# A change to a kernel

A Trainium2 kernel in Tile for eight cores. Each change is traced through the code before it is run; then its result is given, and at the end why.

## The inputs

From the reference program:

~~~python
kernel_name = 'mk_macaron_d1_jaxref_r2_fcdcc5'
_drawn_inputs = setup_float32
def setup_float32(seed: int=0):
    np.random.seed(seed)
    _w = jnp.asarray
    def _L0_attn_setup():
        import jax, jax.numpy as jnp
        import numpy as np
        import math
        B, T, D, H = (2, 1024, 512, 16)
        DH = D // H
        def _rope_tensor(t, dh):
            pos = jnp.arange(t, dtype=jnp.float32)
            angles = pos[:, None] / 10000.0 ** (jnp.arange(0, dh, 2, dtype=jnp.float32) / dh)
            rope = jnp.stack([jnp.cos(angles), jnp.sin(angles)], axis=-1).reshape(t, dh)
            return rope
        def _rotate(x):
            return jnp.stack([-x[..., 1::2], x[..., 0::2]], axis=-1).reshape(x.shape)
        key = jax.random.key(0)
        k1, k2, k3 = jax.random.split(key, 3)
        x = jax.random.normal(k1, (B, T, D), dtype=jnp.float32)
        Wqkv = jax.random.normal(k2, (3 * D, D), dtype=jnp.float32) * 0.02
        bqkv = jnp.zeros((3 * D,), dtype=jnp.float32)
        Wproj = jax.random.normal(k3, (D, D), dtype=jnp.float32) * 0.02
        bproj = jnp.zeros((D,), dtype=jnp.float32)
        return {'x': x, 'Wqkv': Wqkv, 'bqkv': bqkv, 'Wproj': Wproj, 'bproj': bproj}
    _L0_attn_in = _L0_attn_setup()
    def _L0_ffn_setup():
        import jax, jax.numpy as jnp
        import numpy as np
        D_MODEL = 512
        M = 64
        INNER = 16
        key = jax.random.key(0)
        ks = jax.random.split(key, 9)
        def init(k, shape, fan_in):
            bound = 1.0 / np.sqrt(fan_in)
            return jax.random.uniform(k, shape, jnp.float32, -bound, bound)
        x = jax.random.normal(ks[0], (16, 2048, D_MODEL), dtype=jnp.float32)
        Win = init(ks[1], (D_MODEL, M), D_MODEL)
        bin_ = init(ks[2], (M,), D_MODEL)
        W1 = init(ks[3], (M, INNER), 1)
        b1 = init(ks[4], (M, INNER), 1)
        W2 = init(ks[5], (M, INNER), INNER)
        b2 = init(ks[6], (M,), INNER)
        Wout = init(ks[7], (M, D_MODEL), M)
        bout = init(ks[8], (D_MODEL,), M)
        return {'x': x, 'Win': Win, 'bin_': bin_, 'W1': W1, 'b1': b1, 'W2': W2, 'b2': b2, 'Wout': Wout, 'bout': bout}
    _L0_ffn_in = _L0_ffn_setup()
    _d = {'L0_attn_x': _L0_attn_in['x'], 'L0_attn_Wqkv': _L0_attn_in['Wqkv'], 'L0_attn_bqkv': _L0_attn_in['bqkv'], 'L0_attn_Wproj': _L0_attn_in['Wproj'], 'L0_attn_bproj': _L0_attn_in['bproj'], 'L0_ffn_Win': _L0_ffn_in['Win'], 'L0_ffn_bin_': _L0_ffn_in['bin_'], 'L0_ffn_W1': _L0_ffn_in['W1'], 'L0_ffn_b1': _L0_ffn_in['b1'], 'L0_ffn_W2': _L0_ffn_in['W2'], 'L0_ffn_b2': _L0_ffn_in['b2'], 'L0_ffn_Wout': _L0_ffn_in['Wout'], 'L0_ffn_bout': _L0_ffn_in['bout']}
    _x0 = _d['L0_attn_x']
    _d['L0_attn_x'] = jax.random.normal(jax.random.fold_in(jax.random.key(0), 1), (4, 2048, 512), dtype=_x0.dtype)
    del _x0
    return _d
def setup_float32(seed=0):
    import zlib
    import numpy as np
    out = dict(_drawn_inputs(seed))
    spreads = {'L0_attn_bqkv': (0.0, 0.1), 'L0_attn_bproj': (0.0, 0.1)}
    factors = {'L0_ffn_bin_': 8.0}
    for name, (base, spread) in spreads.items():
        noise = np.random.default_rng([zlib.crc32(name.encode()), seed]).standard_normal(out[name].shape)
        drawn = base * np.exp(spread * noise) if base else spread * noise
        out[name] = jnp.asarray(drawn.astype(out[name].dtype))
    for name, factor in factors.items():
        out[name] = (out[name] * factor).astype(out[name].dtype)
    return out
def setup_inputs():
    return {k: jnp.asarray(v).astype(jnp.bfloat16) for k, v in setup_float32(0).items()}
~~~

## The kernel

This version passes the check below.

~~~python
import ml_dtypes
import numpy as np
from concourse import mybir
from concourse.libnrt import (
    TRN2_NUM_CORES_PER_NODE,
    PhysicalAddress,
    get_dma_mask_from_physical,
    logical_to_physical_core_id,
)
F32 = mybir.dt.float32
BF16 = mybir.dt.bfloat16
ACT = mybir.ActivationFunctionType
OP = mybir.AluOpType
POOL = mybir.EngineType.Pool
D = 512
H = 16
DH = 32
NG = 4
NQ = 4
CW = 256
LT = 1024
VW = 33
S_BUFS = 3
W_BUFS = 1
LOW = 2.0 ** -60
LEAD = 5
def input_shard_spec():
    return {"L0_attn_x": (("core_a", "core_b"), None, None)}
def _tables():
    d = np.arange(DH)
    c = np.arange(LT)
    rope = np.zeros((2, 128, 2, LT), np.float32)
    mask = np.zeros((2, 128, 2, 64), np.float32)
    i = np.arange(64)
    for r in range(2):
        t = 128 * (c // 64) + 64 * r + c % 64
        ang = t[None, :] / 10000.0 ** ((d - d % 2)[:, None] / DH)
        tab = np.where((d % 2)[:, None] == 0, np.cos(ang), np.sin(ang))
        rope[r, :, 0] = np.tile(tab, (4, 1))
        rope[r, :, 1] = np.tile(1.0 - tab, (4, 1))
        own = (i[:, None] <= i[None, :]).astype(np.float32)
        other = np.full((64, 64), float(r))
        mask[r, 0:64, 0], mask[r, 64:128, 0] = other, own
        mask[r, 0:64, 1], mask[r, 64:128, 1] = own, other
    rot = np.zeros((128, 128), np.float32)
    for k in range(0, 128, 2):
        rot[k + 1, k] = -1.0
        rot[k, k + 1] = 1.0
    ones = np.zeros((128, 128), np.float32)
    ones[0] = 1.0
    const = np.stack([np.eye(128, dtype=np.float32), rot, ones], 1)
    causal = np.zeros((2, 128, 2, 4, 128), np.float32)
    for r in range(2):
        for j in range(2):
            query = (256 * j + 128 * (np.arange(128) // 64) + 64 * r + np.arange(128) % 64)
            for m in range(4):
                halves = (r, 1 - r) if m % 2 == 0 else (1 - r, r)
                key = np.concatenate([128 * m + 64 * w + i for w in halves])
                causal[r, :, j, m] = np.where(key[None] <= query[:, None], 0.0, -3e38)
    return (x.astype(ml_dtypes.bfloat16) for x in (rope, mask, const, causal))
def kernel(tc, ins, outs):
    nc = tc.nc
    ins = {k: v[tuple(slice(None) for _ in v.shape)] for k, v in ins.items()}
    x_in = ins["L0_attn_x"]
    out = outs[0][:, :, :]
    rope_np, mask_np, const_np, causal_np = _tables()
    rope_d = nc.inline_tensor(rope_np, name="rope_tab")
    mask_d = nc.inline_tensor(mask_np, name="mask_tab")
    causal_d = nc.inline_tensor(causal_np, name="causal_tab")
    const_d = nc.inline_tensor(const_np, name="const_tab")
    nc.scalar.preload_act_table_set("natural_log_exp_and_others")
    from contextlib import ExitStack
    with ExitStack() as es:
        cp = es.enter_context(tc.sbuf_pool(name="cp", bufs=1))
        wp = es.enter_context(tc.sbuf_pool(name="wp", bufs=2))
        early_stack = ExitStack()
        ep = early_stack.enter_context(tc.sbuf_pool(name="ep", bufs=1))
        ps_e = early_stack.enter_context(tc.psum_pool(name="ps_e", bufs=8))
        krecv = [cp.tile([128, NG, CW], BF16, name=f"krecv{q}") for q in range(NQ)]
        vE = [cp.tile([128, 2, H * VW], BF16, name=f"vE{q}") for q in range(NQ)]
        vO = [cp.tile([128, 2, H * VW], BF16, name=f"vO{q}") for q in range(NQ)]
        recv = [
            nc.dram_tensor(f"recv{q}", [4, 512, D], BF16)[:, :, :] for q in range(NQ)
        ]
        again = [
            nc.dram_tensor(f"again{q}", [4, 512, D], BF16)[:, :, :] for q in range(NQ)
        ]
        bads = cp.tile([128, 8, 32], BF16, name="bads")
        shared = [t[:] for t in (*krecv, *vE, *vO)] + recv + again + [bads[:]]
        cc = es.enter_context(
            tc.collective(
                replica_groups=[list(range(8))], shared_outs=shared, sems=2 * NQ + 3
            )
        )
        pid = nc.sync.partition_id()
        r = pid % 2
        const = cp.tile([128, 3, 128], BF16, name="const")
        ident, rotp, onesrow = const[:, 0, :], const[:, 1, :], const[:, 2, :]
        xv = x_in[0].rearrange("(n a w i) d -> w a i n d", n=2 * NQ, a=2, w=2, i=64)
        xall = cp.tile([128, NQ, 2, D], BF16, name="xall")
        xt = [xall[:, q] for q in range(NQ)]
        win = cp.tile([128, 4, 128], BF16, name="win")
        w1 = cp.tile([64, 16], BF16, name="w1")
        w2r = cp.tile([8, 128], BF16, name="w2r")
        brow = ep.tile([1, 1792], BF16, name="brow")
        exw = cp.tile([128, 8 * 128], BF16, name="exw")
        gw = cp.tile([128, 8, 128], BF16, name="gw")
        wout = cp.tile([128, D], BF16, name="wout")
        bprow = cp.tile([128, D], BF16, name="bprow")
        wq_sb = ep.tile([128, 12, D], BF16, name="wq_sb")
        wpr_sb = ep.tile([128, 4, D], BF16, name="wpr_sb")
        rope = cp.tile([128, 2, LT], BF16, name="rope")
        mask = cp.tile([128, 2, 64], BF16, name="mask")
        eps = cp.tile([128, 1], F32, name="eps")
        def load_x(lo, hi):
            for a in range(2):
                nc.sync.dma_start(
                    out=xall[64 * a : 64 * a + 64].rearrange("p q j d -> p (q j) d")[
                        :, 2 * lo : 2 * hi
                    ],
                    in_=xv[bass_ds(r, 1), a, :, 2 * lo : 2 * hi].rearrange(
                        "w i n d -> (w i) n d"
                    ),
                )
        nc.vector.memset(wout[:], 0.0)
        nc.vector.memset(brow[:, 1536:1792], 0.0)
        nc.vector.memset(brow[:, 1600:1601], 1.0)
        nc.vector.memset(brow[:, 1728:1729], 1.0)
        nc.vector.memset(exw[:], 0.0)
        nc.vector.memset(gw[:], 0.0)
        nc.vector.memset(win[:, :, 64:128], 0.0)
        nc.vector.memset(eps[:], 1e-5)
        nc.vector.memset(bprow[:], 0.0)
        load_x(0, 1)
        nc.scalar.dma_start(out=const[:], in_=const_d[:, :, :])
        nc.scalar.dma_start(
            out=win[:, :, 0:64],
            in_=ins["L0_ffn_Win"].rearrange("(k p) m -> p k m", p=128),
        )
        nc.gpsimd.dma_start(out=w1[:], in_=ins["L0_ffn_W1"])
        nc.gpsimd.dma_start(
            out=w2r[:], in_=ins["L0_ffn_W2"].flatten().rearrange("(k p) -> k p", p=128)
        )
        nc.gpsimd.dma_start(out=brow[:, 1536:1600], in_=ins["L0_ffn_bin_"].unsqueeze(0))
        nc.gpsimd.dma_start(out=brow[:, 1664:1728], in_=ins["L0_ffn_b2"].unsqueeze(0))
        nc.scalar.dma_start(out=wout[0:64, :], in_=ins["L0_ffn_Wout"])
        nc.scalar.dma_start(out=wout[64:65, :], in_=ins["L0_ffn_bout"].unsqueeze(0))
        wqv = ins["L0_attn_Wqkv"].rearrange("(k p) d -> p k d", p=128)
        load_x(1, 2)
        nc.sync.dma_start(out=wq_sb[:, 0:6], in_=wqv[:, 0:6])
        nc.sync.dma_start(
            out=brow[:, 0:1536].rearrange("o (c n d) -> o c n d", c=3, d=DH),
            in_=ins["L0_attn_bqkv"].rearrange("(n c d) -> c n d", c=3, d=DH).unsqueeze(0),
        )
        nc.sync.dma_start(out=wq_sb[:, 6:12], in_=wqv[:, 6:12])
        nc.sync.dma_start(
            out=rope[:], in_=rope_d[bass_ds(r, 1)].rearrange("w p k c -> (w p) k c")
        )
        nc.sync.dma_start(
            out=mask[:], in_=mask_d[bass_ds(r, 1)].rearrange("w p k c -> (w p) k c")
        )
        load_x(2, NQ)
        nc.sync.dma_start(
            out=wpr_sb[:], in_=ins["L0_attn_Wproj"].rearrange("(k p) d -> p k d", p=128)
        )
        nc.sync.dma_start(out=bprow[0:1, :], in_=ins["L0_attn_bproj"].unsqueeze(0))
        causal = cp.tile([128, 2, 512], BF16, name="causal")
        nc.sync.dma_start(
            out=causal[:],
            in_=causal_d[bass_ds(r, 1)].rearrange("w p j m c -> (w p) j (m c)"),
        )
        nc.gpsimd.affine_select(
            exw[0:64, :].rearrange("p (m i) -> p m i", i=16),
            w1[:].unsqueeze(1).broadcast_to([64, 64, 16]),
            pattern=[[-1, 64], [0, 16]],
            compare_op=OP.is_equal,
            fill=0.0,
            base=0,
            channel_multiplier=1,
        )
        nc.gpsimd.dma_start(
            out=exw[64:65, :], in_=ins["L0_ffn_b1"].flatten().unsqueeze(0)
        )
        early = [True]
        flip = [0]
        late = {}
        def bank(dt=F32):
            n = 512 if dt == F32 else 1024
            if not late:
                return ps_e.tile([128, n], dt, name="wk")[:]
            if early[0]:
                return late["s"].tile([128, 2 * n], dt, name="sc")[:, 0:n]
            return late["p"].tile([128, n], dt, name="wk")[:]
        def evac(dst, src):
            if early[0]:
                flip[0] += 1
            if early[0] and flip[0] % 2:
                nc.scalar.copy(dst, src)
            else:
                nc.vector.tensor_copy(dst, src)
        bias_f = cp.tile([128, 2], F32, name="bias_f")
        bias_s, bias_g = bias_f[:, 0:1], bias_f[:, 1:2]
        w2c = cp.tile([128, 8], BF16, name="w2c")
        bqk = cp.tile([128, 2, NG], F32, name="bqk")
        bv = cp.tile([128, H, DH], BF16, name="bv")
        wt = cp.tile([128, 3, 4, D], BF16, name="wt")
        wpt = cp.tile([128, 4, D], BF16, name="wpt")
        def small_weights():
            pb = bank()
            for k in range(2):
                nc.tensor.matmul(
                    pb[:, k : k + 1], lhsT=brow[:, 1536 + 128 * k : 1664 + 128 * k],
                    rhs=onesrow[0:1, 0:1], start=True, stop=True, skip_group_check=True,
                )
            nc.vector.tensor_copy(bias_f[:], pb[:, 0:2])
            w2p = ps_e.tile([128, 1024], BF16, name="wk")
            nc.tensor.transpose(w2p[:, 0:8], w2r[:], ident[0:8, 0:8])
            nc.vector.tensor_copy(w2c[:], w2p[:, 0:8])
            nc.gpsimd.affine_select(
                gw[:, :, 0:64],
                w2c[:].unsqueeze(2).broadcast_to([128, 8, 64]),
                pattern=[[128, 8], [-16, 64]],
                compare_op=OP.is_ge,
                fill=0.0,
                base=0,
                channel_multiplier=1,
            )
            nc.gpsimd.affine_select(
                gw[:, :, 0:64],
                gw[:, :, 0:64],
                pattern=[[-128, 8], [16, 64]],
                compare_op=OP.is_ge,
                fill=0.0,
                base=15,
                channel_multiplier=-1,
            )
            yield True
            nc.vector.tensor_scalar(wout[:], wout[:], 0.5, None, op0=OP.mult)
            yield True
        def biases():
            pb = bank()
            for k in range(8):
                nc.tensor.matmul(
                    pb[:, k : k + 1], lhsT=brow[:, 128 * k : 128 * k + 128],
                    rhs=onesrow[0:1, 0:1], start=True, stop=True, skip_group_check=True,
                )
            nc.vector.tensor_copy(bqk[:].rearrange("p c g -> p (c g)"), pb[:, 0:8])
            yield True
            pb = bank()
            nc.tensor.matmul(
                pb[:, 0:512], lhsT=onesrow[0:1, :], rhs=brow[:, 1024:1536],
                start=True, stop=True,
            )
            nc.scalar.copy(bv[:].rearrange("p h d -> p (h d)"), pb[:, 0:512])
            yield True
        def transpose_weights():
            for g in range(NG):
                for kd in range(4):
                    p = bank(BF16)
                    for e in range(3):
                        nc.tensor.transpose(
                            p[:, 128 * e : 128 * e + 128],
                            wq_sb[:, 3 * g + e, 128 * kd : 128 * kd + 128],
                            ident,
                        )
                    nc.scalar.copy(
                        wt[:, :, kd, 128 * g : 128 * g + 128].rearrange(
                            "p c (h d) -> p h c d", h=4
                        ),
                        p[:, 0:384].rearrange("p (h c d) -> p h c d", h=4, c=3),
                    )
                    yield True
        def transpose_wproj():
            for kd in range(4):
                p = bank(BF16)
                for k in range(4):
                    nc.tensor.transpose(
                        p[:, 128 * k : 128 * k + 128],
                        wpr_sb[:, k, 128 * kd : 128 * kd + 128],
                        ident,
                    )
                evac(wpt[:, kd, :], p[:, 0:512])
                yield True
        def stats(src):
            st = wp.tile([128, 2, 6], F32, name="st")
            mv = wp.tile([128, 2, 2], F32, name="mv")
            rs = wp.tile([128, 2], F32, name="rs")
            def tile(j):
                nc.vector.bn_stats(st[:, j], src[:, j])
                nc.vector.bn_aggr(mv[:, j], st[:, j])
            return tile, mv, rs
        def layernorm_t(src, xT, sts=None, js=(0, 1)):
            if sts is None:
                sts = stats(src)
                sts[0](0)
                sts[0](1)
            _, mv, rs = sts
            yield False
            ts = slice(js[0], js[-1] + 1)
            nc.scalar.activation(rs[:, ts], mv[:, ts, 1], ACT.Ln, bias=eps[:])
            nc.scalar.activation(rs[:, ts], rs[:, ts], ACT.Exp, scale=-0.5)
            yield False
            xh = wp.tile([128, 2, D], BF16, name="xh")
            for j in js:
                if early[0] and j:
                    nb = wp.tile([128, 1], F32, name="nb")
                    nc.vector.scalar_tensor_tensor(
                        nb[:], mv[:, j, 0:1], -1.0, rs[:, j : j + 1],
                        op0=OP.mult, op1=OP.mult,
                    )
                    nc.scalar.activation(
                        xh[:, j], src[:, j], ACT.Identity, bias=nb[:],
                        scale=rs[:, j : j + 1],
                    )
                else:
                    nc.vector.tensor_scalar(
                        xh[:, j], src[:, j], mv[:, j, 0:1], rs[:, j : j + 1],
                        op0=OP.subtract, op1=OP.mult,
                    )
            yield False
            yield from transposed(xh, xT, js)
        def transposed(xh, xT, js=(0, 1)):
            p = None
            for j in js:
                if early[0] or j == js[0]:
                    p = bank(BF16)
                o = 0 if early[0] else 512 * (j - js[0])
                for kd in range(4):
                    nc.tensor.transpose(
                        p[:, o + 128 * kd : o + 128 * kd + 128],
                        xh[:, j, 128 * kd : 128 * kd + 128],
                        ident,
                    )
                if early[0]:
                    evac(
                        xT[:, :, 128 * j : 128 * j + 128],
                        p[:, 0:512].rearrange("p (k c) -> p k c", k=4),
                    )
            if not early[0]:
                n = len(js)
                nc.vector.tensor_copy(
                    xT[:, :, 128 * js[0] : 128 * js[0] + 128 * n].rearrange(
                        "p k (j c) -> p j k c", j=n
                    ),
                    p[:, 0 : 512 * n].rearrange("p (j k c) -> p j k c", j=n, k=4),
                )
            yield True
        def ffn(xT, res, dst, sts=None, js=(0, 1)):
            w = 128 * len(js)
            cs = slice(128 * js[0], 128 * js[0] + w)
            p = bank()
            for kd in range(4):
                nc.tensor.matmul(
                    p[:, 0:w], lhsT=win[:, kd, :], rhs=xT[:, kd, cs],
                    start=kd == 0, stop=kd == 3,
                )
            sT = wp.tile([128, CW], BF16, name="sT")
            add_bias(sT[:, cs], p[:, 0:w], bias_s)
            yield True
            hT = wp.tile([128, 8, CW], BF16, name="hT")
            n = 512 // w
            for k in range(0, 8, n):
                p = bank()
                for e in range(n):
                    nc.tensor.matmul(
                        p[:, w * e : w * e + w],
                        lhsT=exw[:, 128 * (k + e) : 128 * (k + e) + 128],
                        rhs=sT[:, cs], start=True, stop=True,
                    )
                dsth = hT[:, k : k + n, cs]
                srch = p[:, 0:512].rearrange("p (e c) -> p e c", e=n)
                if early[0] and (k // n) % 2:
                    nc.scalar.activation(dsth, srch, ACT.Relu)
                else:
                    nc.vector.tensor_scalar(dsth, srch, 0.0, None, op0=OP.max)
                yield True
            p = bank()
            for k in range(8):
                nc.tensor.matmul(
                    p[:, 0:w], lhsT=gw[:, k, :], rhs=hT[:, k, cs],
                    start=k == 0, stop=k == 7,
                )
            gT = wp.tile([128, CW], BF16, name="gT")
            add_bias(gT[:, cs], p[:, 0:w], bias_g)
            yield True
            for j in js:
                p = bank()
                fold = early[0] and j == 1 and res.dtype == BF16
                nc.tensor.matmul(
                    p[:, 0:D], lhsT=gT[:, 128 * j : 128 * j + 128], rhs=wout[:],
                    start=True, stop=not fold,
                )
                if fold:
                    nc.tensor.matmul(
                        p[:, 0:D], lhsT=ident, rhs=res[:, j], start=False, stop=True
                    )
                    nc.scalar.copy(dst[:, j], p[:, 0:D])
                else:
                    nc.vector.tensor_tensor(dst[:, j], p[:, 0:D], res[:, j], op=OP.add)
                if sts is not None:
                    sts[0](j)
                yield True
        def add_bias(dst, src, bias):
            if early[0]:
                nc.scalar.activation(dst, src, ACT.Identity, bias=bias)
            else:
                nc.vector.tensor_scalar(dst, src, bias, None, op0=OP.add)
        x1 = [cp.tile([128, 2, D], F32, name=f"x1_{q}") for q in range(NQ)]
        qT = [cp.tile([128, NG, CW], BF16, name=f"qT{q}") for q in range(NQ)]
        kT = [cp.tile([128, NG, CW], BF16, name=f"kT{q}") for q in range(NQ)]
        vown = [cp.tile([128, 2, H, VW], BF16, name=f"vown{q}") for q in range(NQ)]
        kall = [cp.tile([128, NG, 4, 128], BF16, name=f"kall{q}") for q in range(NQ)]
        for q in range(NQ):
            nc.vector.memset(vown[q][:, :, :, 32:33], 1.0)
        def qk(q, xT, c, dstT):
            xT = xT() if callable(xT) else xT
            cs = slice(CW * q, CW * q + CW)
            for g0 in range(0, NG, 2):
                raw = wp.tile([128, 2, CW], BF16, name="raw")
                p = bank()
                for e in range(2):
                    g = g0 + e
                    for kd in range(4):
                        nc.tensor.matmul(
                            p[:, CW * e : CW * e + CW],
                            lhsT=wt[:, c, kd, 128 * g : 128 * g + 128],
                            rhs=xT[:, kd, :], start=kd == 0, stop=kd == 3,
                        )
                for e in range(2):
                    add_bias(
                        raw[:, e], p[:, CW * e : CW * e + CW],
                        bqk[:, c, g0 + e : g0 + e + 1],
                    )
                yield True
                t1 = wp.tile([128, 2, CW], BF16, name="t1")
                (nc.vector if early[0] else nc.gpsimd).tensor_tensor(
                    t1[:], raw[:],
                    rope[:, 0, cs].unsqueeze(1).broadcast_to([128, 2, CW]),
                    op=OP.mult,
                )
                pr = bank()
                nc.tensor.matmul(
                    pr[:, 0:512], lhsT=rotp,
                    rhs=raw[:].rearrange("p e c -> p (e c)"), start=True, stop=True,
                )
                t2 = wp.tile([128, 2, CW], BF16, name="t2")
                nc.vector.tensor_tensor(
                    t2[:], pr[:, 0:512].rearrange("p (e c) -> p e c", e=2),
                    rope[:, 1, cs].unsqueeze(1).broadcast_to([128, 2, CW]),
                    op=OP.mult,
                )
                yield True
                nc.vector.tensor_tensor(
                    dstT[:, g0 : g0 + 2, :], t1[:], t2[:], op=OP.add
                )
        def vproj(q, xT):
            xT = xT() if callable(xT) else xT
            for j in range(2):
                p = bank()
                for kd in range(4):
                    nc.tensor.matmul(
                        p[:, 0:D], lhsT=xT[:, kd, 128 * j : 128 * j + 128],
                        rhs=wt[:, 2, kd, :], start=kd == 0, stop=kd == 3,
                    )
                nc.vector.tensor_tensor(
                    vown[q][:, j, :, 0:32],
                    p[:, 0:D].rearrange("p (h d) -> p h d", d=DH),
                    bv[:], op=OP.add,
                )
                yield True
        NODE = TRN2_NUM_CORES_PER_NODE
        def send(q):
            ksrc = kT[q][:].rearrange("p g c -> p (g c)")
            kdst = krecv[q][:].rearrange("p g c -> p (g c)")
            vsrc = vown[q][:].rearrange("p j h e -> p (j h e)")
            for arm in tc.SwitchCoreId([POOL], n=NODE):
                peer = int(arm) ^ 1
                pa = PhysicalAddress.from_phys(peer)
                m = get_dma_mask_from_physical(int(arm), peer)
                for dst, src in (
                    (kdst, ksrc),
                    (vE[q][64:128].rearrange("p j e -> p (j e)"), vsrc[0:64]),
                    (vO[q][0:64].rearrange("p j e -> p (j e)"), vsrc[64:128]),
                ):
                    cc.remote_dma(
                        dst, src, remote_sem=cc.sems[q], pid=pa.pnc, routing_id=pa.rid,
                        dma_engine_mask=m,
                    )
            nc.sync.dma_start(
                out=vE[q][0:64].rearrange("p j e -> p (j e)"), in_=vsrc[0:64]
            )
            nc.sync.dma_start(
                out=vO[q][64:128].rearrange("p j e -> p (j e)"), in_=vsrc[64:128]
            )
        def kcopy(q, own):
            for a in range(2):
                dst = kall[q][:].rearrange("p g (j a) s -> p g j a s", a=2)[:, :, :, a]
                src = kT[q] if own else krecv[q]
                src = src[:].rearrange("p g (j a i) -> p g j a i", j=2, a=2)[:, :, :, a]
                lo = 64 * (a if own else 1 - a)
                nc.vector.tensor_copy(dst[:, :, :, lo : lo + 64], src)
        def arrive(q):
            cc.wait_inc(
                cc.sems[q], 48, acquire=[krecv[q][:], vE[q][:], vO[q][:]]
            )
            kcopy(q, False)
        SC = DH ** -0.5
        pidx = [0]
        def units(q, js):
            m = 4 * q
            if len(js) == 2:
                res = [
                    [(2 * i, 0, 256, 0), (2 * i + 1, 0, 256, 256)] for i in range(2 * q)
                ]
                res.append([(m + 1, 64, 192, 0), (m, 0, 256, 192)])
                res.append([(m + 3, 192, 64, 0), (m + 2, 128, 128, 64)])
                return res
            c = 128 * js[0]
            res = [
                [(4 * i + k, c, 128, 128 * k) for k in range(4)] for i in range(q)
            ]
            m += 2 * js[0]
            last = [(m + 1, c + 64, 64, 0), (m, c, 128, 64)]
            if js[0]:
                last += [(m - 2, c, 128, 192), (m - 1, c, 128, 320)]
            return [last] + res
        ysb = {}
        rden = {}
        def vblock(m, h):
            t = vE if m % 2 == 0 else vO
            return t[m // 4][:, (m % 4) // 2, VW * h : VW * h + VW]
        def scores(q, g, u, piece):
            width = sum(s[2] for s in u)
            pt = ptile[pidx[0] % NP]
            pidx[0] += 1
            tiles = [late["s"].tile([128, 2, 512], F32, name="sc") for _ in range(2)]
            for m, c0, w, off in u:
                for h in range(4):
                    nc.tensor.matmul(
                        tiles[h // 2][:, h % 2, off : off + w],
                        lhsT=kall[m // 4][32 * h : 32 * h + 32, g, m % 4, :],
                        rhs=qT[q][32 * h : 32 * h + 32, g, c0 : c0 + w],
                        start=True, stop=True,
                    )
            if width > 256:
                piece()
            for pr in range(2):
                nc.scalar.activation(
                    pt[:, 2 * pr : 2 * pr + 2, 64 : 64 + width],
                    tiles[pr][:, :, 0:width], ACT.Exp, scale=SC,
                )
            if u[0][0] >= 4 * q:
                b = u[1][3]
                dia = pt[:, :, 64 : 64 + 2 * b].rearrange("p h (b c) -> p h b c", b=2)
                dia = dia[:, :, :, 0:64]
                nc.gpsimd.tensor_tensor(
                    dia, dia, mask[:].unsqueeze(1).broadcast_to([128, 4, 2, 64]),
                    op=OP.mult,
                )
            return pt
        accs = {}
        def values(q, js, g, ui, us, pt):
            u = us[ui]
            if ui == 0:
                accs[0] = late["a"].tile([128, 2, 4, VW], F32, name="acc")
                accs[1] = True
            acc = accs[0]
            def holds(tt, c0, w):
                return c0 < 128 * tt + 128 and c0 + w > 128 * tt
            n_last = {}
            for vi, v in enumerate(us):
                for si, (m, c0, w, off) in enumerate(v):
                    for tt in js:
                        if holds(tt, c0, w):
                            n_last[tt] = (vi, si)
            for si, (m, c0, w, off) in enumerate(u):
                for tt in js:
                    if not holds(tt, c0, w):
                        continue
                    lo = 128 * tt - c0
                    for h in range(4):
                        if lo >= 0:
                            st = pt[:, h, 64 + off + lo : 64 + off + lo + 128]
                        else:
                            st = pt[:, h, 0:128]
                        nc.tensor.matmul(
                            acc[:, tt, h, :], lhsT=st, rhs=vblock(m, 4 * g + h),
                            start=accs[1], stop=n_last[tt] == (ui, si),
                            skip_group_check=True,
                        )
                        accs[1] = False
            if ui == len(us) - 1:
                ts = slice(js[0], js[-1] + 1)
                rd = rden[q][:, g, ts]
                nc.vector.reciprocal(rd, acc[:, ts, :, 32:33])
                nc.vector.tensor_tensor(
                    ysb[q][:].rearrange("p t (h d) -> p t h d", h=H)[
                        :, ts, 4 * g : 4 * g + 4, :
                    ],
                    acc[:, ts, :, 0:32], rd.broadcast_to([128, len(js), 4, 32]),
                    op=OP.mult,
                )
        bad = cp.tile([128, 32], BF16, name="bad")
        nc.vector.memset(bad[:], 0.0)
        def check():
            n = 32 * NQ
            good = wp.tile([128, n], F32, name="good")
            cnt = wp.tile([128, 1], F32, name="cnt")
            rd = rden_all[:].rearrange("p q g t h o -> p (q g t h o)")
            nc.vector.tensor_scalar(good[:], rd, LOW, None, op0=OP.is_ge)
            nc.vector.scalar_tensor_tensor(
                good[:], rd, 1.0 / LOW, good[:], op0=OP.is_le, op1=OP.mult
            )
            nc.vector.tensor_reduce(
                cnt[:], good[:], axis=mybir.AxisListType.X, op=OP.add
            )
            nc.vector.tensor_scalar(
                bad[:, 0:1], cnt[:], -1.0, float(n), op0=OP.mult, op1=OP.add
            )
            cc.remote_dma_broadcast_einops(
                bads[:], bad[:], remote_sem=cc.sems[2 * NQ + 1], repeat="R p f -> S p R f"
            )
        def total():
            cc.wait_inc(cc.sems[2 * NQ + 1], 16, acquire=[bads[:]])
            cnt = wp.tile([128, 1], F32, name="cnt")
            cntb = wp.tile([128, 1], BF16, name="cntb")
            nc.vector.tensor_reduce(
                cnt[:], bads[:, :, 0], axis=mybir.AxisListType.X, op=OP.add
            )
            nc.vector.tensor_copy(cntb[:], cnt[:])
            p = bank()
            nc.tensor.matmul(
                p[0:1, 0:1], lhsT=cntb[:], rhs=vown[0][:, 0, 0, 32:33],
                start=True, stop=True,
            )
            flag = wp.tile([1, 1], mybir.dt.int32, name="flag")
            nc.vector.tensor_copy(flag[:], p[0:1, 0:1])
            return nc.values_load(
                flag[0:1, 0:1],
                engines=(ENG.PE, ENG.Activation, ENG.DVE, ENG.Pool, ENG.SP),
                min_val=0, max_val=1 << 18,
            )
        def exact_attention(q, js):
            prob, probT = (
                t[:].rearrange("p h c -> p (h c)")[:, 0:2048] for t in ptile[0:2]
            )
            nk = q + 1
            sc = late["s"].tile([128, 2, 512], F32, name="sc")
            wk = late["p"].tile([128, 1024], BF16, name="wk")
            acc = wk[:].bitcast(F32)[:, 0:VW]
            mx = wp.tile([128, NQ], F32, name="mx")
            nm = wp.tile([128, 1], F32, name="nm")
            def score(g, h, tt, c):
                s = sc[:, c % 2]
                nc.tensor.matmul(
                    s, lhsT=qT[q][32 * h : 32 * h + 32, g, 128 * tt : 128 * tt + 128],
                    rhs=kall[c][32 * h : 32 * h + 32, g].rearrange("p m c -> p (m c)"),
                    start=True, stop=True,
                )
                if c == q:
                    nc.vector.tensor_tensor(s, s, causal[:, tt], op=OP.add)
                return s
            for g in range(NG):
                for h in range(4):
                    for tt in js:
                        for c in range(nk):
                            nc.vector.tensor_reduce(
                                mx[:, c : c + 1], score(g, h, tt, c),
                                axis=mybir.AxisListType.X, op=OP.max,
                            )
                        nc.vector.tensor_reduce(
                            nm[:], mx[:, 0:nk], axis=mybir.AxisListType.X, op=OP.max
                        )
                        nc.vector.tensor_scalar(nm[:], nm[:], -SC, None, op0=OP.mult)
                        for c in range(nk):
                            nc.scalar.activation(
                                prob[:, 512 * c : 512 * c + 512], score(g, h, tt, c),
                                ACT.Exp, scale=SC, bias=nm[:],
                            )
                            for m in range(4):
                                nc.tensor.transpose(
                                    wk[:, 128 * m : 128 * m + 128],
                                    prob[:, 512 * c + 128 * m : 512 * c + 128 * m + 128],
                                    ident,
                                )
                            nc.vector.tensor_copy(
                                probT[:, 512 * c : 512 * c + 512], wk[:, 0:512]
                            )
                        for m in range(4 * nk):
                            nc.tensor.matmul(
                                acc, lhsT=probT[:, 128 * m : 128 * m + 128],
                                rhs=vblock(m, 4 * g + h), start=m == 0, stop=m == 4 * nk - 1,
                            )
                        nc.vector.reciprocal(nm[:], acc[:, 32:33])
                        o0 = DH * (4 * g + h)
                        nc.vector.tensor_scalar(
                            ysb[q][:, tt, o0 : o0 + DH], acc[:, 0:32], nm[:], None,
                            op0=OP.mult,
                        )
            for t in ptile[0:2]:
                nc.vector.memset(t[:, :, 0:64], 0.0)
        def finish(q, js=(0, 1), after_y=None):
            yT = wp.tile([128, 4, CW], BF16, name="yT")
            yield from transposed(ysb[q], yT, js)
            x2 = wp.tile([128, 2, D], F32, name="x2")
            sts = stats(x2)
            for j in js:
                p = bank()
                for kd in range(4):
                    nc.tensor.matmul(
                        p[:, 0:D], lhsT=yT[:, kd, 128 * j : 128 * j + 128],
                        rhs=wpt[:, kd, :], start=kd == 0, stop=False,
                    )
                nc.tensor.matmul(
                    p[:, 0:D], lhsT=onesrow, rhs=bprow[:], start=False, stop=True
                )
                nc.vector.tensor_tensor(x2[:, j], p[:, 0:D], x1[q][:, j], op=OP.add)
                sts[0](j)
                yield True
            xT = wp.tile([128, 4, CW], BF16, name="xT")
            if after_y is not None:
                yield from after_y
            yield from layernorm_t(x2, xT, sts, js)
            yield from ffn(xT, x2, ysb[q], None, js)
        def shipped(q, js=(0, 1)):
            yield from finish(q, js)
            gather(q, js)
        ov = out.rearrange("b (q j a w i) d -> b w q a i j d", q=NQ, j=2, a=2, w=2, i=64)
        def gather(q, js):
            collect(((q, js),), recv, cc.sems[NQ + q + (len(js) == 1 and js[0])])
        def collect(parts, recv, sem):
            for arm in tc.SwitchCoreId([POOL], n=4 * NODE):
                me = int(arm) % NODE
                first = arm.logical - arm.logical % 8
                rank = arm.logical % 8
                peer = logical_to_physical_core_id(first, arm.node_id_4, trn_type="TRN2") % NODE
                pa = PhysicalAddress.from_phys(peer)
                acquired = []
                for q, js in parts:
                    o = ysb[q]
                    t = slice(js[0], js[-1] + 1)
                    acquired.append(recv[q][:, 256 * t.start : 256 * t.stop])
                    dst = recv[q][rank // 2].rearrange(
                        "(j a w i) d -> w a i j d", j=2, a=2, w=2
                    )[rank % 2]
                    for a in range(2 if rank else 0):
                        cc.remote_dma(
                            dst[a, :, t], o[64 * a : 64 * a + 64, t], remote_sem=sem,
                            pid=pa.pnc, routing_id=pa.rid, dma_engine_mask=masks8(me, peer),
                        )
                if rank == 0:
                    cc.wait_inc(sem, 7 * 16 * len(parts), acquire=acquired)
            with tc.If(pid == 0):
                for q, js in parts:
                    o = ysb[q]
                    t = slice(js[0], js[-1] + 1)
                    part = recv[q][0].rearrange("(j a w i) d -> w a i j d", j=2, a=2, w=2)[1]
                    for a in range(2):
                        nc.sync.dma_start(
                            out=ov[0, 0, q, a][:, t], in_=o[64 * a : 64 * a + 64, t]
                        )
                    rows = slice(512 * q + 256 * t.start, 512 * q + 256 * t.stop)
                    nc.sync.dma_start(
                        out=out[1:4, rows, :], in_=recv[q][1:4, 256 * t.start : 256 * t.stop]
                    )
                    for a in range(2):
                        nc.sync.dma_start(out=ov[0, 1, q, a][:, t], in_=part[a][:, t])
        def masks8(a, b):
            m, n = get_dma_mask_from_physical(a, b), 0
            for e in range(16):
                if m >> e & 1:
                    n += 1
                    if n > 8:
                        m &= ~(1 << e)
            return m
        rden_all = cp.tile([128, NQ, NG, 2, 4, 1], F32, name="rden")
        for q in range(NQ):
            ysb[q] = cp.tile([128, 2, D], BF16, name=f"ysb{q}")
            rden[q] = rden_all[:, q]
        x1T = {}
        def x1T_(q):
            return lambda: x1T[q]
        def prework_a(q):
            xT = wp.tile([128, 4, CW], BF16, name="xT")
            yield from layernorm_t(xt[q], xT)
            sts = stats(x1[q])
            yield from ffn(xT, xt[q], x1[q], sts)
            x1T[q] = wp.tile([128, 4, CW], BF16, name="x1T")
            yield from layernorm_t(x1[q], x1T[q], sts)
        def prework_k(q):
            yield from qk(q, x1T[q], 1, kT[q])
            yield from vproj(q, x1T[q])
            kcopy(q, True)
            send(q)
        def prework_q(q):
            yield from qk(q, x1T[q], 0, qT[q])
            if q:
                arrive(q)
        def drain(gen):
            for _ in gen:
                pass
        def prework(q):
            yield from prework_a(q)
            yield from prework_k(q)
            yield from prework_q(q)
        def chain(*gens):
            for gen in gens:
                yield from gen
        def together(*gens):
            gens = list(gens)
            while gens:
                for gen in list(gens):
                    try:
                        next(gen)
                    except StopIteration:
                        gens.remove(gen)
        ENG = mybir.EngineType
        es.enter_context(
            tc.manual_schedule(engines={ENG.PE, ENG.Activation, ENG.DVE, ENG.Pool})
        )
        small = small_weights()
        wts = chain(transpose_weights(), biases())
        c0 = chain(prework_a(0), qk(0, x1T_(0), 1, kT[0]), vproj(0, x1T_(0)))
        c1 = prework_a(1)
        for k, _ in enumerate(c0):
            if k < 3:
                next(small, None)
            if k >= 2:
                next(wts, None)
                next(wts, None)
            if k >= LEAD:
                next(c1, None)
        kcopy(0, True)
        send(0)
        q0 = qk(0, x1T[0], 0, qT[0])
        k1 = chain(c1, prework_k(1))
        together(k1, q0)
        drain(transpose_wproj())
        early[0] = False
        early_stack.close()
        lp = es.enter_context(tc.sbuf_pool(name="lp", bufs=1))
        late["s"] = es.enter_context(tc.psum_pool(name="ps_s", bufs=S_BUFS))
        late["a"] = es.enter_context(tc.psum_pool(name="ps_a", bufs=1))
        late["p"] = es.enter_context(tc.psum_pool(name="ps_w", bufs=W_BUFS))
        NP = 5
        ptile = [lp.tile([128, 4, 576], BF16, name=f"pt{k}") for k in range(NP)]
        for t in ptile:
            nc.gpsimd.memset(t[:, :, 0:64], 0.0)
        steps = []
        for q, js in ((0, (0, 1)), (1, (0, 1)), (2, (0, 1)), (3, (0,)), (3, (1,))):
            us = units(q, js)
            for g in range(NG):
                for ui in range(len(us)):
                    steps.append((q, js, g, ui, us))
        pre = {q: prework(q) for q in range(2, NQ)}
        pre[1] = prework_q(1)
        queue = [pre[1], pre[2], pre[3]]
        def slot():
            for gen in list(queue):
                r = next(gen, None)
                if r is None:
                    queue.remove(gen)
                elif r:
                    return
        LAG = 2
        pts = []
        arrive(0)
        for n, (q, js, g, ui, us) in enumerate(steps):
            if g == 0 and ui == 0:
                while q and pre[q] in queue:
                    slot()
            pts.append(scores(q, g, us[ui], slot))
            if n >= LAG:
                m = steps[n - LAG]
                values(*m, pts[n - LAG])
                if m[2] == NG - 1 and m[3] == len(m[4]) - 1:
                    queue.append(shipped(m[0], m[1]))
                if q < 2:
                    slot()
        for n in range(len(steps) - LAG, len(steps)):
            values(*steps[n], pts[n])
        early[0] = True
        queue.append(shipped(3, (1,)))
        k = 0
        while queue:
            for gen in list(queue):
                if next(gen, None) is None:
                    queue.remove(gen)
            k += 1
            if k == 2:
                check()
        with tc.If(total() > 0, preferred_fallthrough_block=False):
            for q in range(NQ):
                exact_attention(q, (0, 1))
                drain(finish(q))
            collect([(q, (0, 1)) for q in range(NQ)], again, cc.sems[2 * NQ + 2])
def bass_ds(start, size):
    import concourse.bass as bass
    return bass.ds(start, size)
~~~

## The check

Each version is built for the chip and then run in the instruction-level simulator with its race detector on. The run must end, and the outputs must be finite and agree with the reference within bounds. A version can fail by a data race, a semaphore race, a deadlock, NaN or inf, wrong values, a read of memory that it has not written, or a refusal by the build. The simulator fills memory that was never written with NaN and refuses most reads of bytes that still belong to an earlier tile. Tile gives a tile its slot at its first write; tiles of one tag take their slots in the order in which the code first writes them, while other ready work may be reordered; a deadlock over slots is found when the kernel is built. The race detector takes semaphore waits and drains, with what follows from them, as order. Queue order serves between TensorE's matmuls and transposes, except in the row-tile case below; on another engine it does not order a compute instruction's write after an earlier compute instruction's read, whatever the distance. It also counts as data races, when nothing orders them, two engines on one PSUM bank and 32-partition quadrant, reads included; two matmuls from different row tiles of one tiling mode into one bank and quadrant; and two Pool instructions in which different Q7 cores both read or both write the same 16 partitions, the cores being counted from each operand's start partition. A wait on an engine's compute instruction covers its earlier compute instructions. Most reads of SBUF or PSUM bytes last written under another tensor's name are refused, padding included.

## Change 1, to the kernel above

~~~diff
--- before.py
+++ after.py
@@ -282,9 +282,9 @@
                 evac(wpt[:, kd, :], p[:, 0:512])
                 yield True
         def stats(src):
-            st = wp.tile([128, 2, 6], F32, name="st")
-            mv = wp.tile([128, 2, 2], F32, name="mv")
-            rs = wp.tile([128, 2], F32, name="rs")
+            st = wp.tile([128, 2, 6], F32, name="st", bufs=6)
+            mv = wp.tile([128, 2, 2], F32, name="mv", bufs=6)
+            rs = wp.tile([128, 2], F32, name="rs", bufs=6)
             def tile(j):
                 nc.vector.bn_stats(st[:, j], src[:, j])
                 nc.vector.bn_aggr(mv[:, j], st[:, j])
@@ -300,10 +300,10 @@
             nc.scalar.activation(rs[:, ts], mv[:, ts, 1], ACT.Ln, bias=eps[:])
             nc.scalar.activation(rs[:, ts], rs[:, ts], ACT.Exp, scale=-0.5)
             yield False
-            xh = wp.tile([128, 2, D], BF16, name="xh")
+            xh = wp.tile([128, 2, D], BF16, name="xh", bufs=3)
             for j in js:
                 if early[0] and j:
-                    nb = wp.tile([128, 1], F32, name="nb")
+                    nb = wp.tile([128, 1], F32, name="nb", bufs=4)
                     nc.vector.scalar_tensor_tensor(
                         nb[:], mv[:, j, 0:1], -1.0, rs[:, j : j + 1],
                         op0=OP.mult, op1=OP.mult,
@@ -717,7 +717,7 @@
                 nc.vector.tensor_tensor(x2[:, j], p[:, 0:D], x1[q][:, j], op=OP.add)
                 sts[0](j)
                 yield True
-            xT = wp.tile([128, 4, CW], BF16, name="xT")
+            xT = wp.tile([128, 4, CW], BF16, name="xT", bufs=3)
             if after_y is not None:
                 yield from after_y
             yield from layernorm_t(x2, xT, sts, js)
@@ -781,11 +781,11 @@
         def x1T_(q):
             return lambda: x1T[q]
         def prework_a(q):
-            xT = wp.tile([128, 4, CW], BF16, name="xT")
+            xT = wp.tile([128, 4, CW], BF16, name="xT", bufs=3)
             yield from layernorm_t(xt[q], xT)
             sts = stats(x1[q])
             yield from ffn(xT, xt[q], x1[q], sts)
-            x1T[q] = wp.tile([128, 4, CW], BF16, name="x1T")
+            x1T[q] = wp.tile([128, 4, CW], BF16, name="x1T", bufs=3)
             yield from layernorm_t(x1[q], x1T[q], sts)
         def prework_k(q):
             yield from qk(q, x1T[q], 1, kT[q])
@@ -794,8 +794,6 @@
             send(q)
         def prework_q(q):
             yield from qk(q, x1T[q], 0, qT[q])
-            if q:
-                arrive(q)
         def drain(gen):
             for _ in gen:
                 pass
@@ -833,8 +831,7 @@
         kcopy(0, True)
         send(0)
         q0 = qk(0, x1T[0], 0, qT[0])
-        k1 = chain(c1, prework_k(1))
-        together(k1, q0)
+        together(chain(c1, prework_k(1), prework_q(1)), q0, prework_a(2))
         drain(transpose_wproj())
         early[0] = False
         early_stack.close()
@@ -852,9 +849,8 @@
             for g in range(NG):
                 for ui in range(len(us)):
                     steps.append((q, js, g, ui, us))
-        pre = {q: prework(q) for q in range(2, NQ)}
-        pre[1] = prework_q(1)
-        queue = [pre[1], pre[2], pre[3]]
+        pre = {2: chain(prework_k(2), prework_q(2)), 3: prework(3)}
+        queue = [pre[2], pre[3]]
         def slot():
             for gen in list(queue):
                 r = next(gen, None)
@@ -866,16 +862,17 @@
         pts = []
         arrive(0)
         for n, (q, js, g, ui, us) in enumerate(steps):
-            if g == 0 and ui == 0:
-                while q and pre[q] in queue:
+            if g == 0 and ui == 0 and js[0] == 0 and q:
+                while q in pre and pre[q] in queue:
                     slot()
+                arrive(q)
             pts.append(scores(q, g, us[ui], slot))
             if n >= LAG:
                 m = steps[n - LAG]
                 values(*m, pts[n - LAG])
                 if m[2] == NG - 1 and m[3] == len(m[4]) - 1:
                     queue.append(shipped(m[0], m[1]))
-                if q < 2:
+                if q == 2 and n % 2:
                     slot()
         for n in range(len(steps) - LAG, len(steps)):
             values(*steps[n], pts[n])
~~~

### Trace

1. Hunks in the diff's order.
 - `stats`: `st`, `mv`, `rs` go from 2 to 6 slots.
 - `layernorm_t`: `xh` goes to 3 slots, `nb` to 4.
 - `finish`: tag `xT` goes to 3 slots.
 - `prework_a`: the same `xT` tag goes to 3, `x1T` to 3.
 - `prework_q`: `arrive(q)` removed (`cc.sems[q]`, `krecv`, `vE`, `vO`, `kall`).
 - `together`: now runs `chain(c1, prework_k(1), prework_q(1))`, `q0` and `prework_a(2)`.
 - `pre` and `queue`: 1 is gone, 2 has lost its `prework_a`.
 - Step loop: `arrive(q)` at the first step of q = 1, 2, 3; the extra `slot()` runs only for q == 2 and odd n.

2. Does SBUF still hold it? In bytes per partition, cp:
 - `krecv` 8192, `vE` and `vO` 16896, `xall` 8192, `wt` 12288, `wpt` 4096, `x1` 16384;
 - `qT` and `kT` 16384, `vown` 8448, `kall` 16384, `ysb` 8192, `rope` 4096;
 - the rest (`exw`, `gw`, `causal`, `wout`, `bprow`, `bv`, `win`, small ones) about 12.8 KB.

 The sum is about 132.3 KB (132320). wp, one slot of each tag, is about 21312, so 42624 at two slots. The diff adds 3 × 2048 for `xh`, `xT`, `x1T` and about 0.6 KB for the small tags, giving about 49.3 KB. `lp` is 5 × 4608 = 23040, more than the closed `ep` (19968). Total is about 204.7 KB against the roughly 208 KiB (212992) that the Trainium skill's SBUF page gives as usable. About 8 KB remains, so the sum closes. Both `xT` calls name 3, so the tag is consistent.

3. How far is `c1` when `together` starts? `c0` has 4 + 8 + 4 yields in `prework_a(0)`, 4 in `qk` and 2 in `vproj`: 22, k = 0..21. `c1` is stepped at k = 5..21, 17 times, against 16 yields. It is exhausted, so `x1T[1]` exists when `prework_k(1)` evaluates it.

4. Can the three-way interleave deadlock on a two-slot tag? The engines are held to traced order, so it is enough that a tile's first write is not traced before the last access of the tile whose slot it takes.
 - Round 1: A writes raw(K1), B raw(Q0), C writes `st`/`mv`.
 - Round 2: A and B write `t1`, `t2` and finish with their raw; C runs Ln and Exp.
 - Round 3: A adds `t1 + t2`, then takes a new raw in the slot last read in round 2; B does likewise; C writes `xh`.
 - Round 4: A and B take new `t1`, `t2`; their predecessors were read in round 3. C transposes into `xT`.
 - Round 5: A enters `vproj`, B ends, C writes `sT`.
 - Rounds 7 to 11: only A uses raw, `t1`, `t2`. Only C uses `sT`, `hT`, `gT`.

 No tag is overrun. Each `bank()` tile is consumed before its next yield, so eight `wk` slots suffice.

5. Is `prework_a(2)` legal before the early pools close? It reads `xt[2]`, written by `load_x(2, NQ)`, plus `win`, `exw`, `gw`, and `wout`, whose 0.5 scaling was traced at k = 1. Its j = 1 fold adds `ident @ res[:, 1]` into the same bank with `start=False` behind the `start=True` matmul, one accumulation group. It ends in round 17, before `early_stack.close()`. `x1T[2]` is the third `x1T`, so it takes a free slot; `x1T[3]` takes the slot of `x1T[0]`, which `q0` finished long before.

6. Does each `arrive` follow its sends and precede its readers?
 - q = 0: unchanged.
 - q = 1: `send(1)` is traced in round 7 of `together`; `arrive(1)` comes at n = 8, before `scores(1, ...)`.
 - q = 2: pre[2] has 10 yields; `send(2)` comes in its 7th advance, at n = 10, and it is exhausted at n = 16. `arrive(2)` comes at n = 24.
 - q = 3: `while q in pre and pre[q] in queue` guarantees exhaustion before `arrive(3)` at n = 48. For js = (1,), `js[0] == 0` fails, so there is no second wait.

 Each wait still expects 48 = 3 remote DMAs × 16 on its own semaphore, met once. `kcopy(q, False)` writes the peer halves of `kall[q]` and the own halves come from `kcopy(q, True)`, so nothing unwritten is read.

7. Slot progress in the late phase, traced by hand. Pieces at n = 0, 2, 4, 6, 8, 9, 10, 12, 13, 14 advance pre[2]. At n = 16 it ends; pre[3] gives False and `shipped(0)` writes `yT`. At 17 and 18 pre[3] gives False twice and `shipped(0)` writes `x2`. At 20 to 22 pre[3] writes `xT`, `sT`, `hT`.
 For q = 2 there are 20 pieces and 12 odd-step slots, 32 in all. Slots 1 to 6 finish pre[3]'s ffn. In 7 to 9 pre[3] and `shipped(0)` run their False yields while `shipped(1)` writes `yT` and the second `x2`. Slots 10 to 20 finish pre[3]'s yields; 21 to 29 run `shipped(0)`; 30 runs `gather(0)`.

8. Does `x2`, still two slots and long lived, deadlock? `shipped(1)` ends at n = 61, and `shipped(2)` first writes `x2` at n = 62, in the slot of `shipped(0)`, finished in slot 30. `shipped(2)` ends at n = 76; in that same slot `shipped(3,(0,))` first writes `x2`, in the slot of `shipped(1)`. The last, `shipped(3,(1,))`, starts in the tail and takes the slot of `shipped(2)`, finished. No cycle.
 `xh`: pre[3]'s second and that of `shipped(0)` are live together in slots 9 to 21, two of three. `mv`: three live at most of six. `hT` and `sT`: the `shipped(0)` ones come after pre[3]'s ffn.

9. Can core 0's wait in `collect` hang? `gather(0)` at slot 30 waits for seven ranks. By then core 0 has issued send(0) to send(3), the last at about slot 17. Every rank reaches its own `gather(0)` needing only arrivals 0 to 2. `gather(1)` (n = 61) and `gather(2)` (n = 76) come after `arrive(3)`, whose sends are already out. No cross-core cycle.

10. PSUM and tail. Late pools are 6 + 1 + 1 = 8 banks, unchanged. The lone `wk` slot is never held across a yield, and `acc` is replaced only after its final unit is traced. In the tail `shipped(3,(0,))` stands at its `xT` transpose with its `xh` written; `shipped(3,(1,))` trails by several yields, so two-slot tags hold. `check()` at k == 2 still comes after all `values`, so `rden` is full.

11. Weighing. No certain fault was found. The riskiest new access is `arrive(1)` with its read of `krecv[1]`, moved out of the generator; it closes on `prework_k(1)` calling `send(1)` inside `together`, and on `arrive(q)` standing before `scores`. The remaining doubts are the per-tile `bufs=` argument, whose handling is not printed, and the 8 KB of SBUF left. The forecast is a pass.

Verdict before the run: it passes the check (chance of passing: 87 in 100).

### Result

The version passed the check.

## Why change 1 passed

A near version deadlocked:

~~~text
concourse.bass_interp.DeadlockException: Deadlock detected!
Tile x2_7317 (needed by I-7327, InstTensorTensor from kernel.py::717) is waiting for a slot of tag 'x2' (without tag= or offset=, a tile's tag is its name) of pool 'wp' (bufs=2); all of that tag's slots are held by x2_5480, x2_6969.
Tile sc_7347 (needed by I-7348, InstMatmult from kernel.py::389) is waiting for a slot of tag 'sc' (without tag= or offset=, a tile's tag is its name) of pool 'ps_s' (bufs=3); all of that tag's slots are held by sc_7321, sc_7337, sc_7340.
If the tiles on a line above must be live at the same time, raise bufs= for their tag or give some of them another tag.
[cut]
~~~

From that version to this one:

~~~diff
--- before.py
+++ after.py
@@ -873,4 +873,6 @@
                 if m[2] == NG - 1 and m[3] == len(m[4]) - 1:
                     queue.append(shipped(m[0], m[1]))
+                if q == 2 and n % 2:
+                    slot()
         for n in range(len(steps) - LAG, len(steps)):
             values(*steps[n], pts[n])
~~~

The weakest place is the tail. `x2` keeps two slots, and `shipped(3, (1,))` needs the fifth `x2` there, in the slot of `shipped(2)`. The line that protects it is `if q == 2 and n % 2:` with its `slot()`: 12 extra advances beside 20 pieces let `shipped(0)` finish before q = 3, `shipped(1)` at n = 61 and `shipped(2)` at n = 76.

Without it, hand tracing gives 20 slots in q = 2, just enough for the yields of `pre[3]`. `shipped(0)` ends at n = 59, `shipped(1)` at n = 72, and at n = 79 `shipped(2)` still owes one `hT` group, `gT` and both output adds, which read its `x2`. The tail's second round then writes `x2` for `shipped(3, (1,))` before those adds.

The message fits: two `x2` tiles hold both slots, likely those of `shipped(2)` and `shipped(3, (0,))`. The waiting `sc` tile also fits the tail, where `early[0] = True` sends `bank()` to `late["s"]`.

The rule, from the code's `tc.manual_schedule` and the message: on an engine kept in written order, a tile first written there cannot take a slot whose last reader is written later on that same engine.

On a chip. No chip run of this version is shown, and a pass in the simulator leaves that open.

The trace in hindsight. The forecast was right. Step 8 decided it, with step 7's slot count: `shipped(2)` finished at n = 76 before the last `x2`; both recount correctly.

Step 8 is false in "live together in slots 9 to 21": the second `xh` of `pre[3]` is last read by its transpose in slot 10, so the overlap is slots 9 to 10.

Step 9 is false in "`gather(0)` at slot 30 waits for seven ranks": `cc.wait_inc` here only declares a count and holds no engine; the later reads of `recv` wait for it. The absence of a hang still follows.

The result settles the two doubts of step 11: the build took `bufs=` per tile, and SBUF held everything.

To carry over. When a change moves or thins the calls that advance interleaved generators under a fixed engine order, recount for each long-lived tag, here `x2`, whether the slot's last reader is written before the next tile's first write, through to the tail.
